# Hidden-activation quantisation and transpose copy in the FFN phase: engine assignment, fp16 offset encoding and a column-sum correction for the down projection

A Trainium2 kernel in raw Bass, reviewed for correctness before it was run.

## The reference

~~~python
import numpy as np
import jax
import jax.numpy as jnp
def _softmax(x, axis=-1):
    return jax.nn.softmax(x, axis=axis)
def _gelu(x):
    return jax.nn.gelu(x, approximate=True)
def _silu(x):
    return jax.nn.silu(x)
def _sigmoid(x):
    return jax.nn.sigmoid(x)
def _layernorm(x, axis=-1, eps=1e-05):
    m = jnp.mean(x, axis=axis, keepdims=True)
    v = jnp.var(x, axis=axis, keepdims=True)
    return (x - m) / jnp.sqrt(v + eps)
def _scatter_add(tgt, idx, src, axis=0):
    return tgt.at[idx].add(src)
def _segment_sum(src, seg, n):
    return jax.ops.segment_sum(src, seg, n)
kernel_name = 'mk_xattn_ffn_d1_seqx_r8_f024b9'
def setup_inputs(seed: int=0):
    np.random.seed(seed)
    _w = jnp.asarray
    def _rec_inputs():
        import jax
        import jax.numpy as jnp
        _rk = jax.random.key(seed)
        x = 7.22e-05 + 1 * jax.random.normal(jax.random.fold_in(_rk, 1), (8, 256, 256), jnp.float32)
        _lenS = 256 - jax.random.randint(jax.random.fold_in(_rk, 7), (8,), 0, max(1, 256 // 4) + 1, jnp.int32)
        _lenS2 = 64 - jax.random.randint(jax.random.fold_in(_rk, 8), (8,), 0, max(1, 64 // 4) + 1, jnp.int32)
        _ctx_512P = jax.random.normal(jax.random.fold_in(_rk, 11), (8, 16, 64), jnp.float32)
        _ctx_512c = jax.random.dirichlet(jax.random.fold_in(_rk, 511), 0.3 * jnp.ones((16,), jnp.float32), (8, 64))
        _ctx_512t = jnp.einsum('bsk,bkd->bsd', _ctx_512c, _ctx_512P)
        _ctx_512t = _ctx_512t * jax.lax.rsqrt(jnp.mean(jnp.square(_ctx_512t)) + 1e-12) * 0.953939
        ctx_512 = -0.000514642 + 1.00011 * (_ctx_512t + 0.3 * jax.random.normal(jax.random.fold_in(_rk, 611), (8, 64, 64), jnp.float32))
        return (x, ctx_512)
    x, ctx_512 = _rec_inputs()
    def _L0_xattn_setup():
        import jax, jax.numpy as jnp
        import numpy as np
        B, S, H, NH, L = (2, 256, 256, 16, 64)
        HD = H // NH
        key = jax.random.key(seed)
        k1, k2, k3, k4, k5 = jax.random.split(key, 5)
        scale = 0.02
        return {'q': jax.random.normal(k1, (B, S, H), dtype=jnp.float32), 'latent_kv': jax.random.normal(k2, (B, S, L), dtype=jnp.float32), 'Wq': jax.random.normal(k3, (H, H), dtype=jnp.float32) * scale, 'Wkv_expand': jax.random.normal(k4, (2 * H, L), dtype=jnp.float32) * scale, 'Wout': jax.random.normal(k5, (H, H), dtype=jnp.float32) * scale}
    _L0_xattn_all = _L0_xattn_setup()
    _L0_xattn_in = {k: v for k, v in _L0_xattn_all.items() if k in ('Wq', 'Wkv_expand', 'Wout')}
    del _L0_xattn_all
    def _L0_ffn_setup():
        import jax, jax.numpy as jnp
        import numpy as np
        EPS = 1e-08
        def _rmsnorm(x, g):
            return g * (x * jax.lax.rsqrt(jnp.mean(x * x, axis=-1, keepdims=True) + EPS))
        def _act_quant(x):
            scale = 127.0 / jnp.clip(jnp.max(jnp.abs(x), axis=-1, keepdims=True), 0.0001, None)
            y = jnp.clip(jnp.round(x * scale), -128, 127) / scale
            return x + jax.lax.stop_gradient(y - x)
        def _ternary_quant(w):
            s = jnp.mean(jnp.abs(w))
            wq = jnp.round(jnp.tanh(w / (s + EPS))) * jnp.arctanh(s)
            return w + jax.lax.stop_gradient(wq - w)
        def _linear_bit(x, w, g):
            xq = _act_quant(_rmsnorm(x, g))
            wq = _ternary_quant(w)
            return jnp.einsum('bsd,od->bso', xq, wq)
        key = jax.random.key(seed)
        k = jax.random.split(key, 4)
        B, S, D, H = (4, 256, 256, 1024)
        std_up = float(np.sqrt(2.0 / (D + H)))
        std_dn = float(np.sqrt(2.0 / (H + D)))
        return {'x': jax.random.normal(k[0], (B, S, D), dtype=jnp.float32), 'w1': jax.random.normal(k[1], (H, D), dtype=jnp.float32) * std_up, 'g1': jnp.ones((D,), dtype=jnp.float32), 'w2': jax.random.normal(k[2], (H, D), dtype=jnp.float32) * std_up, 'g2': jnp.ones((D,), dtype=jnp.float32), 'w3': jax.random.normal(k[3], (D, H), dtype=jnp.float32) * std_dn, 'g3': jnp.ones((H,), dtype=jnp.float32)}
    _L0_ffn_all = _L0_ffn_setup()
    _L0_ffn_in = {k: v for k, v in _L0_ffn_all.items() if k in ('w1', 'g1', 'w2', 'g2', 'w3', 'g3')}
    del _L0_ffn_all
    return {'x': x, 'ctx_512': ctx_512, 'L0_xattn_Wq': _L0_xattn_in['Wq'], 'L0_xattn_Wkv_expand': _L0_xattn_in['Wkv_expand'], 'L0_xattn_Wout': _L0_xattn_in['Wout'], 'L0_ffn_w1': _L0_ffn_in['w1'], 'L0_ffn_g1': _L0_ffn_in['g1'], 'L0_ffn_w2': _L0_ffn_in['w2'], 'L0_ffn_g2': _L0_ffn_in['g2'], 'L0_ffn_w3': _L0_ffn_in['w3'], 'L0_ffn_g3': _L0_ffn_in['g3']}
def reference(x, ctx_512, L0_xattn_Wq, L0_xattn_Wkv_expand, L0_xattn_Wout, L0_ffn_w1, L0_ffn_g1, L0_ffn_w2, L0_ffn_g2, L0_ffn_w3, L0_ffn_g3):
    import jax
    import jax.numpy as jnp
    def _L0_xattn_ref(q, latent_kv, Wq, Wkv_expand, Wout):
        import jax, jax.numpy as jnp
        import numpy as np
        B, S, H, NH, L = (2, 256, 256, 16, 64)
        HD = H // NH
        b, sq, _ = q.shape
        sk = latent_kv.shape[1]
        qp = q @ Wq.T
        kv = latent_kv @ Wkv_expand.T
        k, v = jnp.split(kv, 2, axis=-1)
        qh = qp.reshape(b, sq, NH, HD).transpose(0, 2, 1, 3)
        kh = k.reshape(b, sk, NH, HD).transpose(0, 2, 1, 3)
        vh = v.reshape(b, sk, NH, HD).transpose(0, 2, 1, 3)
        inv_sqrt_d = 1.0 / jnp.sqrt(jnp.float32(HD))
        scores = jnp.einsum('bhqd,bhkd->bhqk', qh, kh) * inv_sqrt_d
        causal = jnp.tril(jnp.ones((sq, sk), dtype=bool))
        scores = jnp.where(causal, scores, jnp.finfo(scores.dtype).min)
        attn = jax.nn.softmax(scores, axis=-1)
        out = jnp.einsum('bhqk,bhkd->bhqd', attn, vh)
        out = out.transpose(0, 2, 1, 3).reshape(b, sq, H)
        return out @ Wout.T
    def _L0_ffn_ref(x, w1, g1, w2, g2, w3, g3):
        import jax, jax.numpy as jnp
        import numpy as np
        EPS = 1e-08
        def _rmsnorm(x, g):
            return g * (x * jax.lax.rsqrt(jnp.mean(x * x, axis=-1, keepdims=True) + EPS))
        def _act_quant(x):
            scale = 127.0 / jnp.clip(jnp.max(jnp.abs(x), axis=-1, keepdims=True), 0.0001, None)
            y = jnp.clip(jnp.round(x * scale), -128, 127) / scale
            return x + jax.lax.stop_gradient(y - x)
        def _ternary_quant(w):
            s = jnp.mean(jnp.abs(w))
            wq = jnp.round(jnp.tanh(w / (s + EPS))) * jnp.arctanh(s)
            return w + jax.lax.stop_gradient(wq - w)
        def _linear_bit(x, w, g):
            xq = _act_quant(_rmsnorm(x, g))
            wq = _ternary_quant(w)
            return jnp.einsum('bsd,od->bso', xq, wq)
        swish = jax.nn.silu(_linear_bit(x, w1, g1))
        x_v = _linear_bit(x, w2, g2)
        h = swish * x_v
        return _linear_bit(h, w3, g3)
    x = x + _L0_xattn_ref(_layernorm(x, axis=-1), ctx_512, L0_xattn_Wq, L0_xattn_Wkv_expand, L0_xattn_Wout)
    x = x + _L0_ffn_ref(_layernorm(x, axis=-1), L0_ffn_w1, L0_ffn_g1, L0_ffn_w2, L0_ffn_g2, L0_ffn_w3, L0_ffn_g3)
    return x
_drawn_inputs = setup_inputs
def setup_inputs(seed=0):
    import zlib
    import numpy as np
    out = dict(_drawn_inputs(seed))
    spreads = {'L0_ffn_g1': (1.0, 0.2), 'L0_ffn_g2': (1.0, 0.2), 'L0_ffn_g3': (1.0, 0.2)}
    factors = {'L0_xattn_Wq': 26.669}
    for name, (base, spread) in spreads.items():
        noise = np.random.default_rng([zlib.crc32(name.encode()), seed]).standard_normal(out[name].shape)
        drawn = base * np.exp(spread * noise) if base else spread * noise
        out[name] = jnp.asarray(drawn.astype(out[name].dtype))
    for name, factor in factors.items():
        out[name] = (out[name] * factor).astype(out[name].dtype)
    return out
~~~

## The kernel before

This version passed the check below.

Parts that the change does not touch are left out, as marked.

~~~python
import concourse.bass as bass
from concourse import mybir
from contextlib import ExitStack
fp32 = mybir.dt.float32
bf16 = mybir.dt.bfloat16
i16 = mybir.dt.int16
ALU = mybir.AluOpType
ACT = mybir.ActivationFunctionType
AX = mybir.AxisListType
P = 128
ROUND = 1.5 * 2.0 ** 23
INT_BIAS = 0x4080
MASKED = -3.0e38
CLIP = 1e-4
def need(engine, semaphore, value):
    if isinstance(value, int) and value <= 0:
        return
    engine.wait_ge(semaphore, value)
def build_program(nc, x_d, ctx_d, wq_d, wkv_d, wout_d, w1_d, g1_d, w2_d, g2_d, w3_d, g3_d, out_d):
    B, S, D = x_d.shape
    SK, L = ctx_d.shape[1:]
    H = w1_d.shape[0]
    NH = 16
    HD = D // NH
    TB = S // P
    DC = D // P
    HC = H // P
    HPC = NH // DC
    PR = HPC // 2
    BD = TB * D
    NT = B * TB
    WN = H * D // P
    BLK = WN // P
    stack = ExitStack()
    with stack:
        def sb(name, shape, dt=fp32):
            return stack.enter_context(nc.sbuf_tensor(name, shape, dt))
        def bank(name, columns=512):
            return stack.enter_context(nc.psum_tensor(name, [P, columns], fp32))
        def sem(name):
            return stack.enter_context(nc.semaphore(name))
# ... lines 42 to 113 left out
        pT_done, pT_ready, pv_done, rT_done, rT_ready, attnT_ready = map(sem, (
            "pT_done", "pT_ready", "pv_done", "rT_done", "rT_ready", "attnT_ready"))
        wo_done, bank4_free = sem("wo_done"), sem("bank4_free")
        abs_done, wsum_done, ws_step, inv_ready, ln_in, ln_out, ath_ready = map(sem, (
            "abs_done", "wsum_done", "ws_step", "inv_ready", "ln_in", "ln_out", "ath_ready"))
        tanh_ready, tern_ready, wT_done, wT_ready = map(sem, (
            "tanh_ready", "tern_ready", "wT_done", "wT_ready"))
        AHEAD = 6
        def from_(b, first):
# ... lines 123 to 131 left out
        fb_mv = sb("fb_mv", [P, TB, 2])
        fb_ve = sb("fb_ve", [P, TB])
        one_eps = sb("one_eps", [P, TB])
        eps_eps = sb("eps_eps", [P, TB])
        rms_eps = sb("rms_eps", [P, 1])
        fb_a = sb("fb_a", [P, TB])
        m_x = sb("m_x", [P, TB, 2])
        m_ahead = sb("m_ahead", [P, AHEAD * TB * 2])
        rm_x = sb("rm_x", [P, TB, 2])
        qs_x = sb("qs_x", [P, TB, 2])
        dq_x = sb("dq_x", [P, B * TB * 2])
        root_x = sb("root_x", [P, B * TB * 2])
        round_c = sb("round_c", [P, 2])
        q_x = sb("q_x", [P, TB, 2, D])
        xqT = sb("xqT", [P, B * TB, 2 * DC, P], bf16)
        gate = sb("gate", [P, 2, H])
        hh = sb("hh", [P, 2, H])
        sq_junk = sb("sq_junk", [P, 2, H], bf16)
        sum_sq = sb("sum_sq", [P, 2])
        c_h = sb("c_h", [P, 2, H])
        c_max = sb("c_max", [P, 2])
        r_h = sb("r_h", [P, 2])
        ms_h = sb("ms_h", [P, 2])
        bound_x = sb("bound_x", [P, B * TB * 2])
        bound_h = sb("bound_h", [P, 2])
        m_h = sb("m_h", [P, 2])
        rm_h = sb("rm_h", [P, 2])
        qs_h = sb("qs_h", [P, 2])
        dq_h = sb("dq_h", [P, 2])
        q_h = sb("q_h", [P, 2, H])
        hT = sb("hT", [P, 2, HC, P], bf16)
        y = sb("y", [P, 2, D])
        b_bn, b_stats, xc_ready, u_ready, b_ve, b_a, u_max_ready = map(sem, (
            "b_bn", "b_stats", "xc_ready", "u_ready", "b_ve", "b_a", "u_max_ready"))
        um_scaled, mx_ready, m_kept, rmx_ready, qsx_ready, dqx_ready, rootx_ready, boundx_ready = map(sem, (
            "um_scaled", "mx_ready", "m_kept", "rmx_ready", "qsx_ready", "dqx_ready", "rootx_ready", "boundx_ready"))
        qx_ready, xT_done, xqT_ready = map(sem, ("qx_ready", "xT_done", "xqT_ready"))
        up1_done, up2_done, gate_ready, hh_ready, sq_ready, c_ready, cm_ready = map(sem, (
            "up1_done", "up2_done", "gate_ready", "hh_ready", "sq_ready", "c_ready", "cm_ready"))
        bound_ready, w_down_ready, ms_ready, r_ready, mh_ready, rmh_ready, qsh_ready, dqh_ready = map(sem, (
            "bound_ready", "w_down_ready", "ms_ready", "r_ready", "mh_ready", "rmh_ready", "qsh_ready", "dqh_ready"))
        qh_ready, hT_done, hT_ready, down_done, y_ready = map(sem, (
            "qh_ready", "hT_done", "hT_ready", "down_done", "y_ready"))
        stored = (sem("stored_even"), sem("stored_odd"))
        last_c_ready = sem("last_c_ready")
        def low_half(ap):
            return ap.bitcast(bf16).rearrange("p (n two) -> p n two", two=2)[:, :, 0]
        def schedule(engine, slot):
            for T in range(1, 3 * TB):
                slot(T, T % TB, T // TB)
            with engine.Fori(3, B - 2) as j:
                for t in range(TB):
                    slot(TB * j + t, t, j)
            for T in range(NT - 2 * TB, NT + 3):
                slot(T, T % TB, T // TB)
        def live_tile(T):
            return not isinstance(T, int) or 0 <= T < NT
        def last_tile(T):
            return isinstance(T, int) and T == NT - 1
        def tile_cols(b, t, n=D):
            return bass.ds(b * BD + t * D, n)
        with nc.Block() as block:
            @block.sync
            def _(sp):
# ... lines 196 to 204 left out
                for i, w in enumerate((w1_d, w2_d, w3_d)):
                    sp.dma_start(w_in[:, i * WN:(i + 1) * WN].rearrange("p (n c) -> p n c", c=w.shape[1]),
                                 w.rearrange("(n p) c -> p n c", p=P)).then_inc(w_ld[i], 16)
                load_x(3, B - 3).then_inc(x_in, 16)
# ... lines 209 to 212 left out
                def store(T, t):
                    need(sp, y_ready, T + 1)
                    sp.dma_start(out_d.rearrange("b s d -> (b s) d")[bass.ds(T * P, P), :],
                                 y[:, t, :]).then_inc(stored[t], 16)
                with sp.Fori(0, B) as j:
# ... lines 218 to 222 left out
            def _(pool):
                g = nc.gpsimd
                g.memset(ident[:], 1.0).then_inc(ones_set, 1)
                g.memset(mask_h[:], 0.0).then_inc(ones_set, 1)
                g.memset(head_of[:], 1.0).then_inc(ones_set, 1)
                g.memset(key_half[:], 1.0).then_inc(ones_set, 1)
                g.memset(neg_half[:], -0.5)
                g.memset(neg_one[:], -1.0)
                g.memset(ln_eps[:], 1e-5)
                g.memset(one_eps[:], 1.0 + 1e-8)
                g.memset(eps_eps[:], 1e-13)
                g.memset(rms_eps[:], 1e-8)
                g.memset(round_c[:, 0:1], ROUND + INT_BIAS)
                g.memset(round_c[:, 1:2], -float(INT_BIAS))
                g.memset(ones[:], 1.0).then_inc(const_set, 1)
                pool.wait_ge(ones_set, 4)
                g.affine_select(out=ident[:], in_=ident[:], compare_op=ALU.is_equal, fill=0.0, base=0,
                                pattern=[[-1, P]], channel_multiplier=1).then_inc(ident_set, 1)
                g.affine_select(out=mask_h[:], in_=mask_h[:], compare_op=ALU.is_ge, fill=MASKED, base=0,
                                pattern=[[0, HPC], [-1, SK]], channel_multiplier=1).then_inc(const_set, 1)
                g.affine_select(out=head_of[:], in_=head_of[:], compare_op=ALU.is_ge, fill=0.0, base=0,
                                pattern=[[-HD, HPC]], channel_multiplier=1).then_inc(ones_set, 1)
                g.affine_select(out=key_half[:, 0:1], in_=key_half[:, 0:1], compare_op=ALU.is_ge, fill=0.0,
                                base=SK - 1, pattern=[[0, 1]], channel_multiplier=-1)
                g.affine_select(out=key_half[:, 1:2], in_=key_half[:, 1:2], compare_op=ALU.is_ge, fill=0.0,
                                base=-SK, pattern=[[0, 1]], channel_multiplier=1)
                pool.wait_ge(ones_set, 5)
                g.affine_select(out=head_of[:], in_=head_of[:], compare_op=ALU.is_ge, fill=0.0, base=HD - 1,
                                pattern=[[HD, HPC]], channel_multiplier=-1).then_inc(const_set, 1)
                def norm(b):
                    need(pool, stats_done, b + 1)
                    g.tensor_tensor(out=ln_ve[:], in0=ln_mv[:, :, 1], in1=ln_eps[:], op=ALU.add).then_inc(ve_done, 1)
                    need(pool, ve_done, b + 1)
                    need(pool, n_ready, b)
# ... lines 257 to 294 left out
                def factor(b):
                    need(pool, b_stats, b + 1)
                    g.tensor_tensor(out=fb_ve[:], in0=fb_mv[:, :, 1], in1=one_eps[:], op=ALU.mult).then_inc(b_ve, 1)
                    need(pool, b_ve, 2 * b + 1)
                    g.tensor_tensor(out=fb_ve[:], in0=fb_ve[:], in1=eps_eps[:], op=ALU.add).then_inc(b_ve, 1)
                    need(pool, b_ve, 2 * b + 2)
                    need(pool, qsx_ready, b)
# ... lines 302 to 312 left out
                        factor(j - 2)
                    if live(j + 2):
                        keys(j + 2)
                    if live(j + 3):
                        norm(j + 3)
                    if from_(j, 2):
                        scaled(j - 2)
                    if live(j + 1):
                        values(j + 1)
                        half_sums(j + 1)
                def gained(T, t):
                    need(pool, hh_ready, T + 1)
                    g.tensor_tensor(out=c_h[:, t, :], in0=hh[:, t, :], in1=g3b[:], op=ALU.mult).then_inc(c_ready, 1)
                def scales(T, t, b):
                    now, before = slice(t, t + 1), slice(1 - t, 2 - t)
                    if live_tile(T - 1):
                        need(pool, cm_ready, T)
                        need(pool, bound_ready, T)
                    if live_tile(T):
                        need(pool, sq_ready, T + 1)
                        g.tensor_tensor(out=ms_h[:, now], in0=sum_sq[:, now], in1=rms_eps[:],
                                        op=ALU.add).then_inc(ms_ready, 1)
                    if live_tile(T - 1):
                        g.tensor_scalar(m_h[:, before], c_max[:, before], bound_h[:, before], 127.0, ALU.mult,
                                        ALU.max).then_inc(mh_ready, 1)
                    if live_tile(T):
                        need(pool, ms_ready, T + 1)
                        g.tensor_tensor(out=r_h[:, now], in0=ms_h[:, now], in1=neg_half[:, 0:1],
                                        op=ALU.pow).then_inc(r_ready, 1)
                    if live_tile(T - 1):
                        need(pool, mh_ready, T)
                        need(pool, y_ready, T - 2)
                        g.tensor_tensor(out=dq_h[:, before], in0=m_h[:, before], in1=w_down[:],
                                        op=ALU.mult).then_inc(dqh_ready, 1)
                    if live_tile(T):
                        need(pool, r_ready, T + 1)
                        need(pool, boundx_ready, b + 1)
                        g.tensor_tensor(out=bound_h[:, now], in0=r_h[:, now], in1=bound_x[:, bass.ds(2 * T + 1, 1)],
                                        op=ALU.mult).then_inc(bound_ready, 1)
                def slot(T, t, b):
                    if live_tile(T) and not last_tile(T):
                        gained(T, t)
                    if t == 0 and late(b + AHEAD):
# ... lines 356 to 373 left out
            def _(pe):
# ... lines 375 to 418 left out
                def probs_T(b, t):
# ... lines 420 to 422 left out
                    for g in range(2):
                        if t == 0 and g == 1 and isinstance(b, int) and 1 <= b <= 2:
                            pe.wait_ge(wT_ready, 2 * b)
                        if t == 1:
                            need(pe, pT_ready, 4 * b + g + 1)
# ... lines 428 to 431 left out
                def weigh(b):
# ... lines 433 to 435 left out
                    for c in range(DC):
                        for r in range(PR):
                            last = nc.tensor.matmul(bank4[32 * r:32 * r + 32, c * S:(c + 1) * S],
                                                    v_pair[:, c * PR + r, :, :], probsT[:, c * PR + r, :],
                                                    start=True, stop=True)
                    last.then_inc(pv_done, 1)
                def recip_T(b):
# ... lines 443 to 449 left out
                def project(b):
                    need(pe, attnT_ready, b + 1)
                    for t in range(TB):
                        for c in range(DC):
                            last = nc.tensor.matmul(bank4[:, t * D:(t + 1) * D], attnT[:, c, t * P:(t + 1) * P],
                                                    woutT[:, c, :], start=(c == 0), stop=(c == DC - 1))
                    last.then_inc(wo_done, 1)
                def weights_T(i, half):
                    need(pe, tern_ready, i + 1)
                    if half == 0:
                        need(pe, pT_ready, 4 * i + 4)
                    else:
                        need(pe, wT_ready, 2 * i + 1)
                    for n in range(BLK // 2):
                        block = half * BLK // 2 + n
                        last = nc.tensor.matmul(bank7[:].bitcast(bf16)[:, n * P:(n + 1) * P],
                                                w_tern[:, block * P:(block + 1) * P], ident_h[:],
                                                is_transpose=True, start=True, stop=True)
                    last.then_inc(wT_done, 1)
                def keep_warm(n):
                    for _ in range(n):
                        nc.tensor.matmul(wide[:, 1536:1536 + P], ones[:], ones[:], start=True, stop=True)
                pe.wait_ge(const_set, 1)
                keep_warm(4)
                pe.wait_ge(wq_ld, 16)
                square_T(bank7, wq_in).then_inc(wqT_done, 1)
                keep_warm(5)
                normT(0)
                pe.wait_ge(ctx_ld, 16)
                for n in range(B * SK // P):
                    last = transpose(bank4[0:L, n * P:(n + 1) * P], ctx_in[:, n, :])
                last.then_inc(ctxT_done, 1)
# ... lines 482 to 489 left out
                for c in range(DC):
                    last = nc.tensor.matmul(wide[:, (2 + c) * 512:(3 + c) * 512], wkvT[:, c * P:(c + 1) * P],
                                            ctxT[:, :, 0, :], start=True, stop=True)
                last.then_inc(kT_done, 1)
                values_of(0)
# ... lines 495 to 539 left out
                    if i is not None:
                        weights_T(i, 0)
                    weigh(j)
                    recip_T(j)
                    if i is not None:
                        weights_T(i, 1)
                    if live(j + 3):
                        normT(j + 3)
                pe.wait_ge(abs_done, 3)
                nc.tensor.matmul(bank6[:, 0:3], ones[:], abs_sum[:], start=True, stop=True).then_inc(wsum_done, 1)
                for j in range(3):
                    iteration(j, j)
                pe.wait_ge(wT_ready, 6)
                with pe.Fori(3, 5) as j:
                    iteration(j)
                iteration(5)
                iteration(6)
                def xqT_cols(T, n):
                    return xqT[:].rearrange("p t n k -> p (t n k)")[:, bass.ds((T * 2 * DC + n) * P, P)]
                def up(T, t, b, w):
                    if w == 0:
                        need(pe, xqT_ready, b + 1)
                        need(pe, gate_ready, T)
                    else:
                        need(pe, hh_ready, T)
                    w_cols = wT[:, w * WN:(w + 1) * WN].rearrange("p (n c k) -> p n c k", c=DC, k=P)
                    for n in range(H // 512):
                        for c in range(DC):
                            last = nc.tensor.matmul(wide[:, (w * 2 + n) * 512:(w * 2 + n + 1) * 512],
                                                    xqT_cols(T, w * DC + c), w_cols[:, 4 * n:4 * n + 4, c, :],
                                                    start=(c == 0), stop=(c == DC - 1))
                    last.then_inc((up1_done, up2_done)[w], 1)
                def hidden_T(T, t):
                    need(pe, qh_ready, T + 1)
                    need(pe, hT_ready, T - 1)
                    for n in range(HC):
                        last = transposed(hT_banks[t], q_h[:, t, n * P:(n + 1) * P], n)
                    last.then_inc(hT_done, 1)
                def down(T, t):
                    need(pe, hT_ready, T + 1)
                    if isinstance(T, int) and T in (1, 3):
                        pe.wait_ge(xqT_ready, AHEAD + 1 + T // 2)
                    need(pe, y_ready, T - 1)
                    w_cols = wT[:, 2 * WN:3 * WN].rearrange("p (o n k) -> p n o k", o=DC, k=P)
                    for n in range(HC):
                        last = nc.tensor.matmul(down_banks[t][:, 0:D], hT[:, t, n, :], w_cols[:, n, :, :],
                                                start=(n == 0), stop=(n == HC - 1))
                    last.then_inc(down_done, 1)
                def slot(T, t, b):
                    if live_tile(T + 1):
                        up(T + 1, 1 - t, b + t, 1)
                    if live_tile(T + 2):
                        up(T + 2, t, b + 1, 0)
                    if live_tile(T - 2):
                        down(T - 2, t)
                    if live_tile(T - 1):
                        hidden_T(T - 1, 1 - t)
                    if t == 0 and late(b + AHEAD - 1) and b > 0:
                        need(pe, y_ready, 2 * (b - 1))
                        tokens_T(b + AHEAD - 1, bank7)
                need(pe, shifted, 2 * B)
                up(0, 0, 0, 0)
# ... lines 602 to 607 left out
                recip_T(7)
                tokens_T(4, bank7)
                slot(0, 0, 0)
                project(7)
                tokens_T(5, bank7)
                need(pe, bank4_free, B + 1)
                schedule(pe, slot)
            @block.scalar
            def _(act):
# ... lines 617 to 647 left out
                def abs_sums(i):
                    a.activation(wT[:, bass.ds(i * WN, WN)], w_in[:, bass.ds(i * WN, WN)], ACT.Abs,
                                 accum_out=abs_sum[:, bass.ds(i, 1)]).then_inc(abs_done, 1)
                def weight_tanh(i):
                    a.activation(w_tanh[:], w_in[:, bass.ds(i * WN, WN)], ACT.Tanh,
                                 scale=w_inv[:, bass.ds(i, 1)]).then_inc(tanh_ready, 1)
                act.dma_start(wq_in[:], wq_d.rearrange("(n p) l -> p n l", p=P)).then_inc(wq_ld, 16)
                normalise(0)
                norm_T_copy(0)
                query_copy(0)
                act.wait_ge(kT_done, 1)
                a.copy(kT[:, 1, :], wide[:, 1536:2048]).then_inc(kT_set, 1)
                for i in range(3):
                    if i == 2:
                        normalise(1)
                        norm_T_copy(1)
                    act.wait_ge(w_ld[i], 16)
                    abs_sums(i)
                query_copy(1)
                for n, bank_ in ((4, bank4), (6, bank7)):
                    act.wait_ge(v_done, n // 2 + 1)
                    a.copy(v_all[:, n:n + 2, :].rearrange("p b d -> p (b d)"), bank_[:]).then_inc(v_set, 1)
                exponentials(0, 0)
# ... lines 671 to 681 left out
                def tokens_T_copy(b, bank_):
                    need(act, xT_done, b + 1)
                    n = TB * 2 * DC * P
                    a.activation(xqT[:].rearrange("p t n k -> p (t n k)")[:, bass.ds(b * n, n)], bank_[:].bitcast(i16),
                                 ACT.Identity, bias=round_c[:, 1:2]).then_inc(xqT_ready, 1)
                def iteration(j, meanwhile=None):
                    if from_(j, 1):
# ... lines 689 to 697 left out
                    if isinstance(j, int) and j == 0:
                        act.wait_ge(woutT_done, 1)
                        a.copy(woutT[:].rearrange("p c s -> p (c s)"), bank5[:]).then_inc(woutT_set, 1)
                    if from_(j, 3):
# ... lines 702 to 705 left out
                    if isinstance(j, int) and j == B - 3:
                        act.wait_ge(ln_in, 1)
                        a.activation(w_ln[:], w_ln[:], ACT.Ln).then_inc(ln_out, 1)
                    if live(j + 2):
                        query_copy(j + 2)
                    if live(j + 1):
                        exponentials(j + 1, 0)
                        exponentials(j + 1, 1)
                act.wait_ge(const_set, 3)
                act.wait_ge(inv_ready, 1)
                for j in range(3):
                    iteration(j, lambda: weight_tanh(j))
                with act.Fori(3, 5) as j:
                    iteration(j)
                iteration(5)
                def silu(T, t, b):
                    need(act, up1_done, T + 1)
                    need(act, dqx_ready, b + 1)
                    a.activation(gate[:, t, :], wide[:, 0:H], ACT.Silu,
                                 scale=dq_x[:, bass.ds(2 * T, 1)]).then_inc(gate_ready, 1)
                def square(T, t, b):
                    need(act, hh_ready, T + 1)
                    need(act, rootx_ready, b + 1)
                    a.activation(sq_junk[:, t, :], hh[:, t, :], ACT.Square, scale=root_x[:, bass.ds(2 * T + 1, 1)],
                                 accum_out=sum_sq[:, t:t + 1]).then_inc(sq_ready, 1)
                def hidden_T_copy(T, t):
                    need(act, hT_done, T + 1)
                    a.activation(hT[:, t, :, :].rearrange("p n k -> p (n k)"), hT_banks[t][:].bitcast(i16), ACT.Identity,
                                 bias=round_c[:, 1:2]).then_inc(hT_ready, 1)
                def slot(T, t, b):
                    if live_tile(T + 1):
                        silu(T + 1, 1 - t, b + t)
                    if live_tile(T):
                        square(T, t, b)
                    if t == 0 and late(b + AHEAD - 1) and b > 0:
                        quantise(b + AHEAD - 1)
                    if t == 1 and late(b + AHEAD - 1) and b > 0:
                        tokens_T_copy(b + AHEAD - 1, bank7)
                    if live_tile(T - 2):
                        hidden_T_copy(T - 2, t)
                recip_T_copy(5)
                quantise(3)
                recip_widen(6)
                probs_T_copy(6, 0)
                tokens_T_copy(3, bank5)
                probs_T_copy(6, 1)
                exponentials(7, 0)
                recip_T_copy(6)
                exponentials(7, 1)
                silu(0, 0, 0)
                probs_T_copy(7, 0)
                quantise(4)
# ... lines 758 to 760 left out
                recip_T_copy(7)
                tokens_T_copy(4, bank7)
                square(0, 0, 0)
                quantise(5)
                tokens_T_copy(5, bank7)
                schedule(act, slot)
            @block.vector
            def _(dve):
# ... lines 769 to 791 left out
                def sums(b):
                    need(dve, half_ready, b + 1)
                    v.tensor_reduce(out=row_sum[:], in_=half_sum[:], op=ALU.add, axis=AX.X).then_inc(sums_ready, 1)
                    need(dve, sums_ready, b + 1)
                    need(dve, recip_wide, b)
# ... lines 797 to 802 left out
                def residual(b):
                    need(dve, wo_done, b + 1)
                    cols = bass.ds(b * BD, BD)
                    v.tensor_tensor(x_sb[:, cols], bank4[:], x_sb[:, cols], ALU.add).then_inc(bank4_free, 1)
                def ternary(i):
                    need(dve, tanh_ready, i + 1)
                    v.tensor_scalar(w_tern[:], w_tanh[:], ROUND, ROUND, ALU.add, ALU.subtract).then_inc(tern_ready, 1)
                def weights_T_copy(i, half):
                    need(dve, wT_done, 2 * i + half + 1)
                    v.tensor_copy(wT[:, (2 * i + half) * (WN // 2):(2 * i + half + 1) * (WN // 2)],
                                  bank7[:].bitcast(bf16)).then_inc(wT_ready, 1)
                dve.wait_ge(ident_set, 1)
                v.tensor_copy(ident_h[:], ident[:]).then_inc(cast_set, 1)
# ... lines 816 to 832 left out
                def values_copy(b, n):
                    dve.wait_ge(v_done, n)
                    v.tensor_copy(v_all[:, b:b + 2, :].rearrange("p b d -> p (b d)"),
                                  (bank4 if b % 4 == 0 else bank7)[:]).then_inc(v_set, 1)
                values_copy(0, 1)
                values_copy(2, 2)
# ... lines 839 to 873 left out
                def token_max(b):
                    need(dve, u_ready, b + 1)
                    v.tensor_reduce(out=u_max[:], in_=u[:], op=ALU.max, axis=AX.X,
                                    apply_absolute_value=True).then_inc(u_max_ready, 1)
                def scales_1(b):
                    need(dve, b_a, b + 1)
# ... lines 880 to 915 left out
                def iteration(j, i=None):
# ... lines 917 to 940 left out
                    if i == 2:
                        weights_T_copy(i, 1)
                    if front:
                        token_max(j - 2)
                        scales_1(j - 2)
                    if from_(j, 1) and not front and i is None:
                        need(dve, b_bn, 2)
                    if from_(j, 1):
                        aggregate_sum(j - 1)
                    if front:
                        scales_2(j - 2)
                    if from_(j, 1):
                        centre(j - 1)
                    if front:
                        scales_3(j - 2)
                    if i is not None and i < 2:
                        weights_T_copy(i, 1)
                    if front:
                        scales_4(j - 2)
                def log_branch():
                    dve.wait_ge(ln_out, 1)
                    step(v.tensor_scalar(log, w_ln[:], 0.5, None, ALU.mult))
                    step(v.tensor_tensor(diff, poly, log, ALU.subtract))
                    step(v.tensor_tensor(diff, diff, small, ALU.mult))
                    step(v.tensor_tensor(w_ath[:], log, diff, ALU.add))
                    v.tensor_scalar(w_ath[:], w_ath[:], 1.0 / 127, None, ALU.mult).then_inc(ath_ready, 1)
                    dve.wait_ge(ath_ready, 1)
                    v.tensor_scalar(w_down[:], w_ath[:, 2:3], CLIP / 127, None, ALU.mult).then_inc(w_down_ready, 1)
                step(v.tensor_tensor(sq, w_s[:], w_s[:], ALU.mult))
                step(v.tensor_scalar(poly, sq, 1.0 / 13, None, ALU.mult))
                for n in (11, 9, 7, 5, 3):
                    step(v.scalar_tensor_tensor(out=poly, in0=poly, scalar=1.0 / n, in1=sq, op0=ALU.add, op1=ALU.mult))
                step(v.scalar_tensor_tensor(out=poly, in0=poly, scalar=1.0, in1=w_s[:], op0=ALU.add, op1=ALU.mult))
                step(v.tensor_scalar(one_minus, w_s[:], -1.0, 1.0, ALU.mult, ALU.add))
                step(v.reciprocal(one_minus, one_minus))
                step(v.tensor_scalar(small, w_s[:], 0.25, None, ALU.is_lt))
                v.scalar_tensor_tensor(out=w_ln[:], in0=w_s[:], scalar=1.0, in1=one_minus, op0=ALU.add,
                                       op1=ALU.mult).then_inc(ln_in, 1)
                iteration(0, 0)
                iteration(1, 1)
                iteration(2, 2)
                with dve.Fori(3, 5) as j:
                    iteration(j)
                iteration(5)
                log_branch()
                kept_product_scales(0, 4)
                iteration(6)
                def gated(T, t):
                    need(dve, gate_ready, T + 1)
                    need(dve, up2_done, T + 1)
                    v.tensor_tensor(hh[:, t, :], gate[:, t, :], wide[:, H:2 * H], ALU.mult).then_inc(hh_ready, 1)
                def gained(T, t):
                    need(dve, hh_ready, T + 1)
                    v.tensor_tensor(c_h[:, t, :], hh[:, t, :], g3b[:], ALU.mult).then_inc(last_c_ready, 1)
                def quantise_hidden(T, t):
                    need(dve, qsh_ready, T + 1)
                    need(dve, hT_done, T - 1)
                    v.tensor_scalar(q_h[:, t, :], c_h[:, t, :], qs_h[:, t:t + 1], ROUND + INT_BIAS, ALU.mult,
                                    ALU.add).then_inc(qh_ready, 1)
                def hidden_max(T, t):
                    if last_tile(T):
                        dve.wait_ge(last_c_ready, 1)
                    else:
                        need(dve, c_ready, T + 1)
                    v.tensor_reduce(out=c_max[:, t:t + 1], in_=c_h[:, t, :], op=ALU.max, axis=AX.X,
                                    apply_absolute_value=True).then_inc(cm_ready, 1)
                def hidden_recip(T, t):
                    need(dve, cm_ready, T + 1)
                    v.reciprocal(rm_h[:, t:t + 1], c_max[:, t:t + 1]).then_inc(rmh_ready, 1)
                def hidden_scale(T, t):
                    one = slice(t, t + 1)
                    need(dve, rmh_ready, T + 1)
                    need(dve, bound_ready, T + 1)
                    v.tensor_scalar(qs_h[:, one], rm_h[:, one], 127.0, bound_h[:, one], ALU.mult, ALU.min).then_inc(qsh_ready, 1)
                def finish(T, t, b):
                    need(dve, down_done, T + 1)
                    need(dve, dqh_ready, T + 1)
                    need(dve, stored[t], 16 * b)
                    v.scalar_tensor_tensor(out=y[:, t, :], in0=down_banks[t][:, 0:D], scalar=dq_h[:, t:t + 1],
                                           in1=x_sb[:, bass.ds(T * D, D)], op0=ALU.mult,
                                           op1=ALU.add).then_inc(y_ready, 1)
                def slot(T, t, b):
                    front, measured = t == 1 and late(b + AHEAD), t == 0 and late(b + AHEAD) and T > 0
                    a = b + AHEAD
                    if live_tile(T) and not (isinstance(T, int) and T == 0):
                        gated(T, t)
                    if last_tile(T):
                        gained(T, t)
                    if live_tile(T - 1):
                        hidden_max(T - 1, 1 - t)
                    if front:
                        token_max(a)
                    if measured:
                        measure_sum(a)
                    if live_tile(T - 3):
                        finish(T - 3, 1 - t, b - 2 + t)
                    if front:
                        scales_1(a)
                    if measured:
                        aggregate_sum(a)
                    if front:
                        scales_2(a)
                    if measured:
                        centre(a)
                    if live_tile(T - 1):
                        hidden_recip(T - 1, 1 - t)
                    if front:
                        scales_3(a)
                    if live_tile(T - 1):
                        hidden_scale(T - 1, 1 - t)
                        quantise_hidden(T - 1, 1 - t)
                    if front:
                        scales_4(a)
                sums(7)
                residual(6)
                root_scales(0, 4)
                gated(0, 0)
                need(dve, bank4_free, 8)
                measure_sum(6)
                token_max(5)
                divide(7)
                scales_1(5)
                aggregate_sum(6)
                scales_2(5)
# ... lines 1065 to 1073 left out
_INS = ["x", "ctx_512", "L0_xattn_Wq", "L0_xattn_Wkv_expand", "L0_xattn_Wout", "L0_ffn_w1", "L0_ffn_g1",
        "L0_ffn_w2", "L0_ffn_g2", "L0_ffn_w3", "L0_ffn_g3"]
def kernel(**inputs):
    import numpy as np
    import concourse.bacc as bacc
    from concourse.bass_utils import run_bass_kernel_spmd
    nc = bacc.Bacc("TRN2", target_bir_lowering=False, num_devices=1)
    arrays, args = {}, []
    for name in _INS:
        a = np.ascontiguousarray(inputs[name])
        arrays[f"in_{name}"] = a
        args.append(nc.dram_tensor(f"in_{name}", a.shape, mybir.dt.from_np(a.dtype), kind="ExternalInput").ap())
    out = nc.dram_tensor("out", inputs["x"].shape, fp32, kind="ExternalOutput").ap()
# ... lines 1087 to 1090 left out
~~~

## The change

The change moves the hidden quantisation from the Vector engine to the Scalar engine, and the PSUM evacuation of the transposed hidden tile the other way. The rounding bias becomes `ROUND + HALF_BIAS`, so the low half of each fp32 word is the fp16 number 1152 + q. `hidden_T_copy` can then move raw words without converting them. The constant 1152 is taken out again inside the down projection: `column_sums` builds the column sums of the ternary w3 once, and a ninth matmul with `offset_h` (-9 on 128 rows) subtracts 1152 times that sum. `sq_junk` shrinks to one slot, and the Vector engine's slot order is rearranged around the new hand-offs.

~~~diff
--- before.py
+++ after.py
@@ -3,15 +3,18 @@
 from contextlib import ExitStack
 fp32 = mybir.dt.float32
 bf16 = mybir.dt.bfloat16
 i16 = mybir.dt.int16
+fp16 = mybir.dt.float16
 ALU = mybir.AluOpType
 ACT = mybir.ActivationFunctionType
 AX = mybir.AxisListType
 P = 128
 ROUND = 1.5 * 2.0 ** 23
 INT_BIAS = 0x4080
 MASKED = -3.0e38
+HALF_BIAS = 0x6480
+HALF_ZERO = 1152.0
 CLIP = 1e-4
 def need(engine, semaphore, value):
     if isinstance(value, int) and value <= 0:
         return
@@ -140,14 +143,14 @@
         rm_x = sb("rm_x", [P, TB, 2])
         qs_x = sb("qs_x", [P, TB, 2])
         dq_x = sb("dq_x", [P, B * TB * 2])
         root_x = sb("root_x", [P, B * TB * 2])
-        round_c = sb("round_c", [P, 2])
+        round_c = sb("round_c", [P, 3])
         q_x = sb("q_x", [P, TB, 2, D])
         xqT = sb("xqT", [P, B * TB, 2 * DC, P], bf16)
         gate = sb("gate", [P, 2, H])
         hh = sb("hh", [P, 2, H])
-        sq_junk = sb("sq_junk", [P, 2, H], bf16)
+        sq_junk = sb("sq_junk", [P, H], bf16)
         sum_sq = sb("sum_sq", [P, 2])
         c_h = sb("c_h", [P, 2, H])
         c_max = sb("c_max", [P, 2])
         r_h = sb("r_h", [P, 2])
@@ -158,9 +161,12 @@
         rm_h = sb("rm_h", [P, 2])
         qs_h = sb("qs_h", [P, 2])
         dq_h = sb("dq_h", [P, 2])
         q_h = sb("q_h", [P, 2, H])
-        hT = sb("hT", [P, 2, HC, P], bf16)
+        hT = sb("hT", [P, 2, HC, P], fp16)
+        ones_h = sb("ones_h", [P, P], fp16)
+        offset_h = sb("offset_h", [P, P], fp16)
+        w_col = sb("w_col", [P, D], fp16)
         y = sb("y", [P, 2, D])
         b_bn, b_stats, xc_ready, u_ready, b_ve, b_a, u_max_ready = map(sem, (
             "b_bn", "b_stats", "xc_ready", "u_ready", "b_ve", "b_a", "u_max_ready"))
         um_scaled, mx_ready, m_kept, rmx_ready, qsx_ready, dqx_ready, rootx_ready, boundx_ready = map(sem, (
@@ -173,8 +179,9 @@
         qh_ready, hT_done, hT_ready, down_done, y_ready = map(sem, (
             "qh_ready", "hT_done", "hT_ready", "down_done", "y_ready"))
         stored = (sem("stored_even"), sem("stored_odd"))
         last_c_ready = sem("last_c_ready")
+        half_set, col_done, col_ready = map(sem, ("half_set", "col_done", "col_ready"))
         def low_half(ap):
             return ap.bitcast(bf16).rearrange("p (n two) -> p n two", two=2)[:, :, 0]
         def schedule(engine, slot):
             for T in range(1, 3 * TB):
@@ -233,8 +240,11 @@
                 g.memset(eps_eps[:], 1e-13)
                 g.memset(rms_eps[:], 1e-8)
                 g.memset(round_c[:, 0:1], ROUND + INT_BIAS)
                 g.memset(round_c[:, 1:2], -float(INT_BIAS))
+                g.memset(round_c[:, 2:3], ROUND + HALF_BIAS)
+                g.memset(ones_h[:], 1.0)
+                g.memset(offset_h[:], -HALF_ZERO / P).then_inc(half_set, 1)
                 g.memset(ones[:], 1.0).then_inc(const_set, 1)
                 pool.wait_ge(ones_set, 4)
                 g.affine_select(out=ident[:], in_=ident[:], compare_op=ALU.is_equal, fill=0.0, base=0,
                                 pattern=[[-1, P]], channel_multiplier=1).then_inc(ident_set, 1)
@@ -321,8 +331,9 @@
                         values(j + 1)
                         half_sums(j + 1)
                 def gained(T, t):
                     need(pool, hh_ready, T + 1)
+                    need(pool, qh_ready, T - 1)
                     g.tensor_tensor(out=c_h[:, t, :], in0=hh[:, t, :], in1=g3b[:], op=ALU.mult).then_inc(c_ready, 1)
                 def scales(T, t, b):
                     now, before = slice(t, t + 1), slice(1 - t, 2 - t)
                     if live_tile(T - 1):
@@ -465,8 +476,16 @@
                         last = nc.tensor.matmul(bank7[:].bitcast(bf16)[:, n * P:(n + 1) * P],
                                                 w_tern[:, block * P:(block + 1) * P], ident_h[:],
                                                 is_transpose=True, start=True, stop=True)
                     last.then_inc(wT_done, 1)
+                def column_sums():
+                    pe.wait_ge(wT_ready, 6)
+                    pe.wait_ge(half_set, 1)
+                    w_cols = wT[:, 2 * WN:3 * WN].rearrange("p (o n k) -> p n o k", o=DC, k=P)
+                    for n in range(HC):
+                        last = nc.tensor.matmul(bank7[:, 0:D], ones_h[:], w_cols[:, n, :, :],
+                                                start=(n == 0), stop=(n == HC - 1))
+                    last.then_inc(col_done, 1)
                 def keep_warm(n):
                     for _ in range(n):
                         nc.tensor.matmul(wide[:, 1536:1536 + P], ones[:], ones[:], start=True, stop=True)
                 pe.wait_ge(const_set, 1)
@@ -548,9 +567,10 @@
                 pe.wait_ge(abs_done, 3)
                 nc.tensor.matmul(bank6[:, 0:3], ones[:], abs_sum[:], start=True, stop=True).then_inc(wsum_done, 1)
                 for j in range(3):
                     iteration(j, j)
-                pe.wait_ge(wT_ready, 6)
+                column_sums()
+                pe.wait_ge(col_ready, 1)
                 with pe.Fori(3, 5) as j:
                     iteration(j)
                 iteration(5)
                 iteration(6)
@@ -581,11 +601,12 @@
                         pe.wait_ge(xqT_ready, AHEAD + 1 + T // 2)
                     need(pe, y_ready, T - 1)
                     w_cols = wT[:, 2 * WN:3 * WN].rearrange("p (o n k) -> p n o k", o=DC, k=P)
                     for n in range(HC):
-                        last = nc.tensor.matmul(down_banks[t][:, 0:D], hT[:, t, n, :], w_cols[:, n, :, :],
-                                                start=(n == 0), stop=(n == HC - 1))
-                    last.then_inc(down_done, 1)
+                        nc.tensor.matmul(down_banks[t][:, 0:D], hT[:, t, n, :], w_cols[:, n, :, :],
+                                         start=(n == 0), stop=False)
+                    nc.tensor.matmul(down_banks[t][:, 0:D], offset_h[:], w_col[:],
+                                     start=False, stop=True).then_inc(down_done, 1)
                 def slot(T, t, b):
                     if live_tile(T + 1):
                         up(T + 1, 1 - t, b + t, 1)
                     if live_tile(T + 2):
@@ -725,14 +746,15 @@
                                  scale=dq_x[:, bass.ds(2 * T, 1)]).then_inc(gate_ready, 1)
                 def square(T, t, b):
                     need(act, hh_ready, T + 1)
                     need(act, rootx_ready, b + 1)
-                    a.activation(sq_junk[:, t, :], hh[:, t, :], ACT.Square, scale=root_x[:, bass.ds(2 * T + 1, 1)],
+                    a.activation(sq_junk[:], hh[:, t, :], ACT.Square, scale=root_x[:, bass.ds(2 * T + 1, 1)],
                                  accum_out=sum_sq[:, t:t + 1]).then_inc(sq_ready, 1)
-                def hidden_T_copy(T, t):
-                    need(act, hT_done, T + 1)
-                    a.activation(hT[:, t, :, :].rearrange("p n k -> p (n k)"), hT_banks[t][:].bitcast(i16), ACT.Identity,
-                                 bias=round_c[:, 1:2]).then_inc(hT_ready, 1)
+                def quantise_hidden(T, t):
+                    need(act, qsh_ready, T + 1)
+                    need(act, hT_done, T - 1)
+                    a.activation(q_h[:, t, :], c_h[:, t, :], ACT.Identity, scale=qs_h[:, t:t + 1],
+                                 bias=round_c[:, 2:3]).then_inc(qh_ready, 1)
                 def slot(T, t, b):
                     if live_tile(T + 1):
                         silu(T + 1, 1 - t, b + t)
                     if live_tile(T):
@@ -740,10 +762,10 @@
                     if t == 0 and late(b + AHEAD - 1) and b > 0:
                         quantise(b + AHEAD - 1)
                     if t == 1 and late(b + AHEAD - 1) and b > 0:
                         tokens_T_copy(b + AHEAD - 1, bank7)
-                    if live_tile(T - 2):
-                        hidden_T_copy(T - 2, t)
+                    if live_tile(T - 1):
+                        quantise_hidden(T - 1, 1 - t)
                 recip_T_copy(5)
                 quantise(3)
                 recip_widen(6)
                 probs_T_copy(6, 0)
@@ -956,8 +978,11 @@
                     if i is not None and i < 2:
                         weights_T_copy(i, 1)
                     if front:
                         scales_4(j - 2)
+                def column_sums_copy():
+                    dve.wait_ge(col_done, 1)
+                    v.tensor_copy(w_col[:], bank7[:, 0:D]).then_inc(col_ready, 1)
                 def log_branch():
                     dve.wait_ge(ln_out, 1)
                     step(v.tensor_scalar(log, w_ln[:], 0.5, None, ALU.mult))
                     step(v.tensor_tensor(diff, poly, log, ALU.subtract))
@@ -978,8 +1003,9 @@
                                        op1=ALU.mult).then_inc(ln_in, 1)
                 iteration(0, 0)
                 iteration(1, 1)
                 iteration(2, 2)
+                column_sums_copy()
                 with dve.Fori(3, 5) as j:
                     iteration(j)
                 iteration(5)
                 log_branch()
@@ -990,14 +1016,15 @@
                     need(dve, up2_done, T + 1)
                     v.tensor_tensor(hh[:, t, :], gate[:, t, :], wide[:, H:2 * H], ALU.mult).then_inc(hh_ready, 1)
                 def gained(T, t):
                     need(dve, hh_ready, T + 1)
+                    need(dve, qh_ready, T - 1)
                     v.tensor_tensor(c_h[:, t, :], hh[:, t, :], g3b[:], ALU.mult).then_inc(last_c_ready, 1)
-                def quantise_hidden(T, t):
-                    need(dve, qsh_ready, T + 1)
-                    need(dve, hT_done, T - 1)
-                    v.tensor_scalar(q_h[:, t, :], c_h[:, t, :], qs_h[:, t:t + 1], ROUND + INT_BIAS, ALU.mult,
-                                    ALU.add).then_inc(qh_ready, 1)
+                def hidden_T_copy(T, t):
+                    need(dve, hT_done, T + 1)
+                    need(dve, down_done, T - 1)
+                    v.tensor_copy(hT[:, t, :, :].rearrange("p n k -> p (n k)").bitcast(fp32),
+                                  hT_banks[t][:]).then_inc(hT_ready, 1)
                 def hidden_max(T, t):
                     if last_tile(T):
                         dve.wait_ge(last_c_ready, 1)
                     else:
@@ -1031,26 +1058,25 @@
                     if front:
                         token_max(a)
                     if measured:
                         measure_sum(a)
-                    if live_tile(T - 3):
-                        finish(T - 3, 1 - t, b - 2 + t)
+                    if live_tile(T - 1):
+                        hidden_recip(T - 1, 1 - t)
+                        hidden_scale(T - 1, 1 - t)
+                    if live_tile(T - 2):
+                        hidden_T_copy(T - 2, t)
                     if front:
                         scales_1(a)
                     if measured:
                         aggregate_sum(a)
                     if front:
                         scales_2(a)
                     if measured:
                         centre(a)
-                    if live_tile(T - 1):
-                        hidden_recip(T - 1, 1 - t)
+                    if live_tile(T - 3):
+                        finish(T - 3, 1 - t, b - 2 + t)
                     if front:
                         scales_3(a)
-                    if live_tile(T - 1):
-                        hidden_scale(T - 1, 1 - t)
-                        quantise_hidden(T - 1, 1 - t)
-                    if front:
                         scales_4(a)
                 sums(7)
                 residual(6)
                 root_scales(0, 4)
~~~

## The check

The check is the build for the chip, then a run in the instruction-level simulator with its race detector on. The run must end, and the outputs must be finite and agree with the reference within bounds. The ways it can end:

A. it passes
B. a data race: two accesses to the same memory (SBUF, PSUM or DRAM) that nothing orders, a PSUM bank conflict among them
C. a semaphore race: a wait that different increments can meet, or an increment or clear that is not ordered with a wait and can change what the wait sees
D. deadlock or hang: instructions wait on each other for ever, whether the build finds the cycle, the simulator stops, or the run times out
E. NaN or inf turns up in an output or on the way
F. wrong values: finite, but they differ from the reference by more than the check allows
G. a read of memory that was never written or still holds another tile's data, or an access out of bounds
H. the build refuses the kernel: no space, an operand or instruction that the hardware rules do not allow, or a check of the builder such as low-precision accumulation
I. the chip stops the program with an error

## The review, before the run

**Encoding and numerics.**
- `ROUND + HALF_BIAS` = 12608640, an integer below 2^24, so the bias is exact. With |q| ≤ 127 the low half is 0x6401..0x64FF, which is 1025..1279 in fp16.
- Read as bf16 by the transpose, or in pairs as fp32 (0x64xx64xx), the bits are finite. The fp32 `tensor_copy` therefore keeps them.
- Sums stay below 1279·1024 ≈ 1.31M, exact in fp32. `w_col` is an integer of at most 1024, exact in fp16, and 128·(-9) = -1152 cancels the offset. No fault found.

**`c_h`.** The new reader is `quantise_hidden` on ACT. Pool `gained(T)` adds `need(pool, qh_ready, T - 1)`, which covers the ACT read of T-2. The last tile's DVE `gained` has the same wait. Safe.

**`qs_h`.** DVE writes it and ACT now reads it; `hidden_scale(T)` has no direct wait on ACT. It waits `bound_ready, T + 1`, which Pool posts in `scales(T)` after `gained(T)` has waited `qh_ready` T-1. For T = 15, DVE's own `gained` waits `qh_ready` 14. Ordered.

**`q_h`, `hT`, `hT_banks`.**
- ACT waits `hT_done, T - 1` before reusing `q_h`.
- DVE waits `down_done, T - 1` before reusing `hT`.
- PE waits `hT_ready, T - 1` before reusing a bank.
- Each of `qh_ready` and `hT_ready` still has a single incrementing engine, one increment per tile, 16 in all.

**Deadlock in the slots.** In slot T:
- DVE `hidden_scale(T-1)` needs Pool slot T-1.
- ACT `quantise_hidden(T-1)` needs that DVE step, and PE `hidden_T(T-1)` needs ACT.
- DVE `hidden_T_copy(T-2)` needs PE slot T-1; `down(T-2)` on PE follows it.
- `finish(T-3)` needs PE slot T-1. Pool's `need(pool, y_ready, T - 2)` needs `finish` in the same slot.

No edge points back. The only front slot with a live `finish` is T = 3 (batch 7). There `scales_1` needs `b_a`, and Pool's block for that batch appears to sit in slot 2 (`t == 0`). The tail closes: copy(15) in slot 17, `finish(15)` in slot 18.

**`column_sums` and bank7.** PE waits `wT_ready, 6`, so the last weight copy has left bank7. `weights_T(2, 0)` had already waited `pT_ready` 12. PE then waits `col_ready` before `iteration(3)` can write bank7 again. DVE reaches `column_sums_copy` after `iteration(2, 2)`, whose inputs appear to come from PE iterations up to 2. `normT(5)` runs just before on PE and its bank is not shown. It follows `weights_T(2, 1)` into bank7, so another bank is very likely.

**Setup.** `ones_h` and `offset_h` are ordered by `half_set` on the later Pool memset. `round_c[:, 2:3]` precedes `const_set`, and ACT waits for 3. SBUF: 2048 bytes per partition freed against 1028 added.

**dtypes.** fp16 `hT` and `ones_h` multiply a `wT` that is almost certainly bf16. The operands are loaded by separate instructions; neither is fp32, so a refusal is unlikely. The upward `.bitcast(fp32)` turns 1024 fp16 into 512 words, contiguous and aligned.

**Least trusted: `sq_junk[:]`.** With two slots, `square(T)` was ordered after `square(T-2)` through `gate_ready` and `hh_ready`. With one slot, `square(T)` overwrites what `square(T-1)` wrote. The chain `hh_ready` T+1 ← `gated(T)` ← `silu(T)` ends before `square(T-1)`, so only ACT program order separates the two writes. The Trainium skill's PSUM page calls the ScalarE queue strict FIFO, and nobody reads the buffer. Its VectorE page describes the same-engine hazard as a read after a write, which this is not. A detector that demands a semaphore for every same-engine pair would still object.

A 64%, B 17%, C 1%, D 6%, E 1%, F 4%, G 1%, H 5%, I 1%

Forecast: A.

## The result

The version failed with a data race.

~~~text
RaceCondition: Single-core race (core 0)
WRITE(sq_junk) without proper synchronization with prior op WRITE(sq_junk) which is Activation instruction #143, but this WRITE is only synchronized with Activation instructions through #142.
Prior Instruction I-2084 : ACT Activation wait:S[rootx_ready]>=1 out=[dt.bfloat16@sq_junk_set:[[1024, 128], [1, 1024]], dt.float32@sum_sq_set+1:[[2, 128], [1, 1]]] in=[dt.float32@hh_set+1024:[[2048, 128], [1, 1024]], 0, dt.float32@root_x_set+3:[[32, 128], [1, 1]], 0] func=ActivationFunctionType.Square  update:S[sq_ready]++1
Current Instruction I-2092 : ACT Activation wait:S[rootx_ready]>=2 out=[dt.bfloat16@sq_junk_set:[[1024, 128], [1, 1024]], dt.float32@sum_sq_set:[[2, 128], [1, 1]]] in=[dt.float32@hh_set:[[2048, 128], [1, 1024]], 0, dt.float32@root_x_set+5:[[32, 128], [1, 1]], 0] func=ActivationFunctionType.Square  update:S[sq_ready]++1
~~~

## The repair

A later version passed the same check. Against the failing version:

~~~diff
--- before.py
+++ after.py
@@ -141,21 +141,21 @@
         m_x = sb("m_x", [P, TB, 2])
         m_ahead = sb("m_ahead", [P, AHEAD * TB * 2])
         rm_x = sb("rm_x", [P, TB, 2])
         qs_x = sb("qs_x", [P, TB, 2])
         dq_x = sb("dq_x", [P, B * TB * 2])
         root_x = sb("root_x", [P, B * TB * 2])
         round_c = sb("round_c", [P, 3])
         q_x = sb("q_x", [P, TB, 2, D])
         xqT = sb("xqT", [P, B * TB, 2 * DC, P], bf16)
-        gate = sb("gate", [P, 2, H])
+        gate = w_in[:, 0:2 * H].rearrange("p (t h) -> p t h", t=2)
         hh = sb("hh", [P, 2, H])
-        sq_junk = sb("sq_junk", [P, H], bf16)
+        sq_junk = sb("sq_junk", [P, 2, H], bf16)
         sum_sq = sb("sum_sq", [P, 2])
         c_h = sb("c_h", [P, 2, H])
         c_max = sb("c_max", [P, 2])
         r_h = sb("r_h", [P, 2])
         ms_h = sb("ms_h", [P, 2])
         bound_x = sb("bound_x", [P, B * TB * 2])
         bound_h = sb("bound_h", [P, 2])
         m_h = sb("m_h", [P, 2])
         rm_h = sb("rm_h", [P, 2])
@@ -741,19 +741,19 @@
                 iteration(5)
                 def silu(T, t, b):
                     need(act, up1_done, T + 1)
                     need(act, dqx_ready, b + 1)
                     a.activation(gate[:, t, :], wide[:, 0:H], ACT.Silu,
                                  scale=dq_x[:, bass.ds(2 * T, 1)]).then_inc(gate_ready, 1)
                 def square(T, t, b):
                     need(act, hh_ready, T + 1)
                     need(act, rootx_ready, b + 1)
-                    a.activation(sq_junk[:], hh[:, t, :], ACT.Square, scale=root_x[:, bass.ds(2 * T + 1, 1)],
+                    a.activation(sq_junk[:, t, :], hh[:, t, :], ACT.Square, scale=root_x[:, bass.ds(2 * T + 1, 1)],
                                  accum_out=sum_sq[:, t:t + 1]).then_inc(sq_ready, 1)
                 def quantise_hidden(T, t):
                     need(act, qsh_ready, T + 1)
                     need(act, hT_done, T - 1)
                     a.activation(q_h[:, t, :], c_h[:, t, :], ACT.Identity, scale=qs_h[:, t:t + 1],
                                  bias=round_c[:, 2:3]).then_inc(qh_ready, 1)
                 def slot(T, t, b):
                     if live_tile(T + 1):
                         silu(T + 1, 1 - t, b + t)
~~~

## Which parts matter

Each of these was run through the same check:

- only the part of the repair at lines 150 to 152 (from `gate = sb("gate", [P, 2, H])`) of the failing version: was refused by the build ("AssertionError: activation free size mismatch: AP[0] has 2048 elements per partition, AP[1] has 1024 elements per partition /   line 1113, in kernel: build_program(nc, *args, out) /   line 636, in build_program: @block.scalar")
- only the part of the repair at lines 750 to 750 (from `a.activation(sq_junk[:], hh[:, t, :], ACT.Square, scale=root_x[:, bass`) of the failing version: was refused by the build ("IndexError: too many indices for AP: access pattern is 2-dimensional, but 3 were indexed /   line 1113, in kernel: build_program(nc, *args, out) /   line 636, in build_program: @block.scalar")

## Why

**The fault.** The change cuts the scratch output of the Square activation to one slot, `sq_junk = sb("sq_junk", [P, H], bf16)`. Every tile then writes the same bytes: `a.activation(sq_junk[:], hh[:, t, :], ACT.Square, ...)`. For tiles 1 and 2, no semaphore path leads from the earlier write to the later one.

**Which tiles.** The message names two ACT instructions. I-2084 reads `root_x` at offset 3, which is 2T+1 for T = 1. It writes `sum_sq` column 1 and waits `rootx_ready` 1, so b = 0. I-2092 reads offset 5, so T = 2, with `sum_sq` column 0 and `rootx_ready` 2. They are `square(1)` and `square(2)`.

**Order of events.**
- ACT slot 1 runs `silu(2)`, `square(1)`, `quantise_hidden(0)`. Slot 2 runs `silu(3)`, `square(2)`.
- `square(2)` waits `hh_ready` 3, posted by DVE `gated(2)`. That waits `gate_ready` 3, posted by `silu(2)`, which stands directly before `square(1)`.
- `silu(3)` waits `up1_done` 4. PE's `up` for tile 3 with w = 0 waits `gate_ready` 3, so this leads back to `silu(2)` as well.
- `quantise_hidden(0)` waits `qsh_ready` 1. That goes through `hidden_scale(0)` and `bound_ready` 1 to `sq_ready` 1, which is `square(0)`.
- The wait that would carry `square(1)` back is Pool's `sq_ready` 2 in `scales`. Its result reaches ACT through `bound_ready` 2, `hidden_scale(1)` and `quantise_hidden(1)`, which stands after `square(2)` in slot 2.

So `square(2)` is ordered after `silu(2)` and no later ACT instruction. This fits "only synchronized with Activation instructions through #142" with `square(1)` as #143.

`square(0)` and `square(1)` share the slot too but were not the pair reported. Between them stand `quantise(5)` and `tokens_T_copy(5, bank7)`. The latter waits `xT_done` 6, which probably depends on `quantise(5)`. The bodies that would confirm this are left out.

**The repair.** Two lines remove the race: the allocation `[P, 2, H]` and the output `sq_junk[:, t, :]`. The nearest earlier write that `square(T)` now overlaps is `square(T-2)`. `silu(T)` stands after `square(T-2)` in ACT's program, and `square(T)` waits on it through `gate_ready` and `hh_ready`. The checker accepts that path. It is a real order between the two writes, so this cures the race and does not merely hide it.

The `gate` line changes another buffer and adds no wait. It cannot order the two writes. It frees 2·1024·4 = 8192 bytes per partition by reusing `w_in`, while the second slot costs 2048.

**What the part runs show.** Neither part builds alone, for a plain reason. With the allocation alone, the old `sq_junk[:]` has 2048 elements against 1024. With the use alone, a two-dimensional tensor gets three indices. The two `sq_junk` lines need each other. The part with the allocation also holds the `gate` line, so no run separates `gate` from the cure.

**Not settled.**
- Whether the two `sq_junk` lines fit in SBUF without the `gate` line. The total would be 1028 bytes per partition above the version that passed. Not run.
- Whether a single slot with `need(act, sq_ready, T)` before the activation would pass. It waits only on an earlier ACT instruction, so it adds no cycle. Not run.
- The checker's full rule. `keep_warm` writes one PSUM region repeatedly from PE with no wait inside a call and passed, so program order was not objected to there.

## On a chip

Harm on a chip is unlikely: no line shown reads `sq_junk`, and the useful result goes to `sum_sq`, which still has a column per parity. The Trainium skill's PSUM page also calls the ScalarE queue strict FIFO. This rests on that page and the visible code; no chip run is shown.

## The review in hindsight

The review found the cause, named it the least trusted place and still forecast A, with B at 17%. Its chain was exact: "`hh_ready` T+1 ← `gated(T)` ← `silu(T)` ends before `square(T-1)`, so only ACT program order separates the two writes." The tool message says the same in instruction numbers.

The step that went wrong came next: "calls the ScalarE queue strict FIFO, and nobody reads the buffer", followed by the remark that the known same-engine hazard is a read after a write, "which this is not". That argues whether the chip would be harmed. The question was whether the detector wants an order between two writes of the same bytes, and whether anyone reads them does not enter into that.

The review did allow that a detector might object, but the forecast rested on ACT program order satisfying it, with no ACT line shown to support that. The diff gave reason for doubt. The passing version kept two slots for an unread buffer, and the review had worked out that those slots had a semaphore path between overwrites. For this buffer, that version's pass was therefore no evidence that bare ACT order is accepted, and after the change that path no longer covered the nearest overwrite.

## What to carry to other kernels

When a change reduces the slots of a buffer, redo the overwrite chain at the new distance, for scratch outputs that nobody reads as well. For two writes by the same engine, PE matmuls such as those of `keep_warm` apart, find an explicit drain between them or a semaphore path that leads back to that engine, through another engine for example, and see which instruction of the first engine the path starts from: here it started one instruction before the earlier write. Here a strict FIFO queue and an unread buffer did not answer the race detector.
